# A change to a kernel

A Trainium2 kernel in raw Bass. Each change is traced through the code before it is run; then its result is given, and at the end why.

## The inputs

From the reference program:

~~~python
kernel_name = 'mk_xattn_seq_d1_seqx_r2_432b35'
~~~

The reference program's inputs, by name, type and shape:

~~~text
x: float32 [16, 256, 512]
ctx_1024: float32 [16, 256, 512]
fside_BxSx2_0: float32 [16, 256, 2]
fside_BxS2x2_0: float32 [16, 256, 2]
mask_BxS2_bf1: bool [16, 256]
L0_xattn_q_norm_g: float32 [512]
L0_xattn_q_norm_b: float32 [512]
L0_xattn_kv_norm_g: float32 [512]
L0_xattn_kv_norm_b: float32 [512]
L0_xattn_in_proj_w: float32 [1536, 512]
L0_xattn_in_proj_b: float32 [1536]
L0_xattn_out_proj_w: float32 [512, 512]
L0_xattn_out_proj_b: float32 [512]
L0_xattn_spatial_scale: float32 [16]
L0_xattn_spatial_offset: float32 [16]
L0_xattn_mlp_norm_g: float32 [512]
L0_xattn_mlp_norm_b: float32 [512]
L0_xattn_mlp_w1: float32 [2048, 512]
L0_xattn_mlp_b1: float32 [2048]
L0_xattn_mlp_w2: float32 [512, 2048]
L0_xattn_mlp_b2: float32 [512]
~~~

## The kernel

This version passes the check below. Parts that the changes do not touch are left out, as marked.

~~~python
from contextlib import ExitStack
import concourse.bass as bass
from concourse import mybir
F32 = mybir.dt.float32
F32R = mybir.dt.float32r
BF16 = mybir.dt.bfloat16
F16 = mybir.dt.float16
U8 = mybir.dt.uint8
ALU = mybir.AluOpType
ACT = mybir.ActivationFunctionType
P = 128
LN_EPS = 1e-05
P_SCALE = 2.0 ** 14
HI, LO = 0, 1
PASSES = ((HI, HI), (HI, LO), (LO, HI))
PV_PASSES = ((0, 0), (0, 1), (0, 2), (1, 0), (1, 1))
class Signal:
    def __init__(self, sem, step=1):
        self.sem, self.step, self.count = sem, step, 0
class Queue:
    def __init__(self):
        self.ops, self.seen = [], {}
    def wait(self, *marks):
        for mark in marks:
            if mark is None:
                continue
            signal, value = mark
            if self.seen.get(id(signal), 0) < value:
                self.seen[id(signal)] = value
                self.ops.append(lambda e, s=signal.sem, v=value: e.wait_ge(s, v))
    def do(self, make, signal=None):
        if signal is None:
            self.ops.append(make)
            return None
        signal.count += signal.step
        self.ops.append(lambda e, s=signal: make(e).then_inc(s.sem, s.step))
        return signal, signal.count
    def run(self, engine):
        for op in self.ops:
            op(engine)
def build_block(nc, x, ctx, tok_xy, q_xy, mask, w_qkv, w_o, w_1, w_2, cols, b_o, b_2, sp_scale, sp_offset, out, x1_dram):
    B, L, D = x.shape
    T = ctx.shape[1]
    H = sp_scale.shape[1]
    HD = D // H
    FF = w_1.shape[1]
    KT = D // P
    LC, TC = L // P, T // P
    HG, HPG = H // 4, 4
    MT = FF // P
    N_ITEMS = B * H
    GROUP_TOK = 512
    N_GROUPS = B * L // GROUP_TOK
    GT = GROUP_TOK // P
    SCORE_SCALE = float(HD) ** -0.5
    assert (L, T, D, HD, KT, HG) == (256, 256, 512, 32, 4, 4)
    es = ExitStack()
    with es:
        ARENA, ARENA_END = 16512, 229344
        at, top = {}, [ARENA]
        def sb(name, shape, dt, off=None):
            size = mybir.dt.size(dt)
            for n in shape[1:]:
                size *= n
            if off is None:
                off = top[0]
                top[0] += (size + 31) // 32 * 32
                assert top[0] <= ARENA_END, (name, top[0])
            at[name] = off
            return nc.alloc_sbuf_tensor_at(name, shape, dt, offset=off)
        ident = sb("ident", [P, P], F32)
        cols_sb = sb("cols", [P, cols.shape[1]], F32)
        scale_neg = sb("scale_neg", [P, H], F32)
        offset_sb = sb("offset", [P, H], F32)
        q_neg = sb("q_neg", [P, B * LC * 2], F32)
        gq = sb("gq", [P, KT], F32)
        bias_qkv = sb("bias_qkv", [P, 12], F32)
# ... lines 78 to 82 left out
        b_o_sb = sb("b_o", [P, D], F32)
        SOFT_RING, PT_RING, STACK_RING = 7, 6, 3
# ... lines 85 to 88 left out
        w_qkv_sb = sb("w_qkv_sb", [P, 2, KT, 3 * D], F32R)
        xT = sb("xT", [P, 2, 2, 2, KT, L], F32R)
        raw = sb("raw", [P, 4, D], F32)
        tok_rows = sb("tok_rows", [P, 2, T], F32)
        sq = sb("sq", [P, LC, T], F32)
        stack = sb("stack", [P, STACK_RING, HPG, 2, L], F32R)
        qk_parts = sb("qk_parts", [P, 3, 2, L], F32R)
        v_rest = sb("v_rest", [P, D], F32)
        soft = sb("soft", [P, SOFT_RING, LC, T], F32)
        pT = sb("pT", [P, PT_RING, 2, TC * L], F16)
        v_parts = sb("v_parts", [P, 2, TC, 3, D], BF16)
        dist = sb("dist", [P, 2, LC, T], F32)
        attnT = sb("attnT", [P, 2, 2, HG, L], F32R)
        w_o_sb = sb("w_o_sb", [P, 2, KT, D], F32R)
        mask_u8 = sb("mask_u8", [P, T], U8)
        mask_row = sb("mask_row", [P, 2, T], F32)
        CHUNKS, CHUNK = MT // 4, 4
        chunk_bytes = 2 * KT * CHUNK * P * 4
        w_1_sb = [sb(f"w_1_{c}", [P, 2, KT, CHUNK * P], F32R, at["w_qkv_sb"] + c * chunk_bytes) for c in range(CHUNKS)]
        w_2_at = (at["stack"] + chunk_bytes // 2, at["soft"], at["soft"] + chunk_bytes, at["w_o_sb"])
# ... lines 109 to 113 left out
        x1_g = [sb(f"x1_g{g}", [P, GT, D], F32, off) for g, off in enumerate((at["raw"], at["soft"] + 2 * chunk_bytes))]
# ... lines 115 to 122 left out
        def bank(name):
            return es.enter_context(nc.psum_tensor(name, [P, 512], F32))
        ps_s = [bank("ps_s0"), bank("ps_s1")]
        ps_pt = [bank("ps_pt0"), bank("ps_pt1")]
        ps_pv = bank("ps_pv")
        ps_tr = bank("ps_tr")
        ps_qk = bank("ps_qk")
        ps_vo = bank("ps_vo")
        def sig(name, step=1):
            return Signal(es.enter_context(nc.semaphore(name)), step)
        def dsig(name):
            return sig(name, 16)
        pe, act, dve, pool, sp = Queue(), Queue(), Queue(), Queue(), Queue()
        s_cols, s_small, s_bo = dsig("s_cols"), dsig("s_small"), dsig("s_bo")
        cols_in = sp.do(lambda e: e.dma_start(cols_sb[:], cols), s_cols)
        small_in = None
        for dst, src in ((scale_neg[:], sp_scale.to_broadcast([P, H])), (offset_sb[:], sp_offset.to_broadcast([P, H])),
                         (q_neg[:], q_xy)):
            small_in = sp.do(lambda e, d=dst, s=src: e.dma_start(d, s), s_small)
        bo_in = sp.do(lambda e: e.dma_start(b_o_sb[:], b_o.to_broadcast([P, D])), s_bo)
        G_Q, B_Q, G_KV, B_KV, B_IN, G_M, B_M, B_1 = 0, 4, 8, 12, 16, 28, 32, 36
        s_id, s_cst = sig("s_id"), sig("s_cst")
        pool.wait(pool.do(lambda e: e.memset(ident[:], 0.0), s_id))
        ident_done = pool.do(lambda e: e.affine_select(out=ident[:], in_=ident[:], compare_op=ALU.not_equal, fill=1.0,
                                                       base=0, pattern=[[-1, P]], channel_multiplier=1), s_id)
        pool.wait(ident_done)
        ones_done = pool.do(lambda e: e.memset(stack[96:97, :, :, 0, :].bitcast(F32), 1.0), s_id)
        pool.wait(ones_done)
        half_done = pool.do(lambda e: e.memset(neg_half[:], -0.5), s_id)
        dve.wait(cols_in, small_in)
        dve.do(lambda e: e.tensor_scalar(scale_neg[:], scale_neg[:], -1.0, None, ALU.mult), s_cst)
        gq_done = dve.do(lambda e: e.tensor_scalar(gq[:], cols_sb[:, G_Q:G_Q + KT], SCORE_SCALE, None, ALU.mult), s_cst)
        consts_done = dve.do(lambda e: e.tensor_scalar(q_neg[:], q_neg[:], -1.0, None, ALU.mult), s_cst)
        s_w = [dsig("s_w0"), dsig("s_w1")]
        s_w_hi, s_w_lo, s_bmm, s_bcol = sig("s_w_hi"), sig("s_w_lo"), sig("s_bmm"), sig("s_bcol")
        stages = (raw[:], soft[:, 0:4, :, :].rearrange("p a b c -> p a (b c)"))
        w_lo_done = {}
        bmm_done = None
        def weight_parts(sec, k):
            if sec < 3:
                return [w_qkv_sb[:, part, k, sec * D:(sec + 1) * D] for part in (HI, LO)]
            return [w_o_sb[:, part, k, :] for part in (HI, LO)]
        for sec in range(4):
            stage = stages[sec % 2]
            src = w_o if sec == 3 else w_qkv[:, sec * D:(sec + 1) * D]
            sp.wait(w_lo_done.get(sec - 2), bmm_done if sec >= 2 else None)
            w_in = sp.do(lambda e, d=stage, s=src.rearrange("(k p) n -> p k n", p=P): e.dma_start(d, s), s_w[sec % 2])
            if sec < 3:
                b_ln = B_Q if sec == 0 else B_KV
                pe.wait(w_in, cols_in)
                for m in range(KT):
                    for k in range(KT):
                        mm = lambda e, m=m, k=k, sec=sec, st=stage, b=b_ln: e.matmul(
                            ps_tr[:, sec * KT + m:sec * KT + m + 1], st[:, k, m * P:(m + 1) * P],
                            cols_sb[:, b + k:b + k + 1], start=(k == 0), stop=(k == KT - 1))
                        last = pe.do(mm, s_bmm if (m, k) == (KT - 1, KT - 1) else None)
                bmm_done = last
            act.wait(w_in, gq_done)
            dve.wait(w_in)
            for k in range(KT):
                hi, lo = weight_parts(sec, k)
                g = {0: gq[:, k:k + 1], 3: 1.0}.get(sec, cols_sb[:, G_KV + k:G_KV + k + 1])
                hi_done = act.do(lambda e, o=hi, i=stage[:, k, :], g=g: e.activation(o, i, ACT.Copy, scale=g), s_w_hi)
                dve.wait(hi_done, gq_done)
                w_lo_done[sec] = dve.do(lambda e, o=lo, i=stage[:, k, :], g=g, h=hi: e.scalar_tensor_tensor(
                    out=o, in0=i, scalar=g, in1=h.bitcast(F32), op0=ALU.mult, op1=ALU.subtract), s_w_lo)
        stage_free = (w_lo_done[3], w_lo_done[2], bmm_done)
        dve.wait(bmm_done)
        dve.wait(dve.do(lambda e: e.tensor_tensor(bias_qkv[:], ps_tr[:, 0:12], cols_sb[:, B_IN:B_IN + 12], ALU.add), s_bcol))
        bcol_done = dve.do(lambda e: e.tensor_scalar(bias_qkv[:, 0:KT], bias_qkv[:, 0:KT], SCORE_SCALE, None, ALU.mult), s_bcol)
        s_raw = [dsig(f"s_raw{i}") for i in range(4)]
        s_st, s_ag, s_ve, s_rs, s_ap = sig("s_st"), sig("s_ag"), sig("s_ve"), sig("s_rs"), sig("s_ap")
        s_xtr, s_xhi, s_xlo = sig("s_xtr"), sig("s_xhi"), sig("s_xlo")
        s_qk, s_qkhi, s_qklo = sig("s_qk"), sig("s_qkhi"), sig("s_qklo")
        s_stack = [dsig(f"s_stack{i}") for i in range(4)]
        s_v, s_va, s_vr, s_vb, s_vc = [sig(n) for n in ("s_v", "s_va", "s_vr", "s_vb", "s_vc")]
# ... lines 199 to 204 left out
        done = {}
        FIRST_USE = ("xlo_last", "qklo_last", "vo_free", "vc_last", "x1st_last", "gy_last")
        def got(*key):
            if key not in done and (key[0] in FIRST_USE or any(i < 0 for i in key[1:])):
                return None
            return done[key]
        CTX, X = 1, 0
        x_rows = x.rearrange("b (c p) d -> (b c) p d", p=P)
        c_rows = ctx.rearrange("b (c p) d -> (b c) p d", p=P)
        def load_tile(b, i):
            src = (x_rows if i < 2 else c_rows)[b * 2 + i % 2]
            sp.wait(got("xtr", b - 1, i), *(stage_free if b == 0 else ()))
            done["raw", b, i] = sp.do(lambda e: e.dma_start(raw[:, i, :], src), s_raw[i])
        def load_geometry(b):
            sp.wait(got("sq", b - 1))
            done["xy", b] = sp.do(lambda e, b=b: e.dma_start(
                tok_rows[:], tok_xy[b:b + 1].to_broadcast([P, 2, T])), s_xy)
            sp.wait(got("mrow_conv", b - 1))
            done["mask", b] = sp.do(lambda e, b=b: e.dma_start(mask_u8[96:97, :], mask[b:b + 1, :]), s_mu)
        def norm_stats(b, i):
            dve.wait(got("raw", b, i), got("ap", b - 1, i), got("rstd", b - 1, i // 2))
            st = dve.do(lambda e: e.bn_stats(stats[:, i, :], raw[:, i, :]), s_st)
            dve.wait(st)
            done["ag", b, i] = dve.do(lambda e: e.bn_aggr(mean_var[:, i, :], stats[:, i, :]), s_ag)
        def norm_eps(b, which):
            pair = slice(2 * which, 2 * which + 2)
            dve.wait(got("ag", b, 2 * which + 1), got("rstd", b - 1, which))
            done["ve", b, which] = dve.do(lambda e: e.tensor_scalar(
                var_eps[:, pair], mean_var[:, pair, 1], LN_EPS, None, ALU.add), s_ve)
        def norm_rstd(b, which):
            pair = slice(2 * which, 2 * which + 2)
            pool.wait(got("ve", b, which), half_done, got("ap", b - 1, 2 * which + 1))
            done["rstd", b, which] = pool.do(lambda e: e.tensor_tensor(rstd[:, pair], var_eps[:, pair], neg_half[:, pair], ALU.pow), s_rs)
        def norm_apply(b, i):
            dve.wait(got("rstd", b, i // 2))
            done["ap", b, i] = dve.do(lambda e: e.tensor_scalar(
                raw[:, i, :], raw[:, i, :], mean_var[:, i, 0:1], rstd[:, i:i + 1], ALU.subtract, ALU.mult), s_ap)
        def x_transpose(b, i):
            pe.wait(got("ap", b, i), got("xlo_last"), ident_done, bcol_done)
            for k in range(KT):
                tr = lambda e, i=i, k=k: e.transpose(ps_tr[:, k * P:(k + 1) * P], raw[:, i, k * P:(k + 1) * P], ident[:])
                last = pe.do(tr, s_xtr if k == KT - 1 else None)
            done["xtr", b, i] = last
# ... lines 248 to 255 left out
            done["xlo", b, i] = done["xlo_last",] = dve.do(lambda e, o=lo, s=src, h=hi: e.tensor_tensor(
                o, s, h.bitcast(F32), ALU.subtract), s_xlo)
        def qk_steps(G, which):
            b, hg = divmod(G, HG)
            ring = b % 2
            steps = []
            for k in range(KT):
                for wp, xp in PASSES:
                    first, last = (k, wp, xp) == (0, 0, 0), (k, wp, xp) == (KT - 1,) + PASSES[-1]
                    col = which * D + hg * P
                    mm = lambda e, k=k, wp=wp, xp=xp, f=first, l=last, c=col: e.matmul(
                        ps_qk[:, which * L:(which + 1) * L], w_qkv_sb[:, wp, k, c:c + P], xT[:, ring, which, xp, k, :], start=f, stop=l)
                    def step(mm=mm, f=first, l=last):
                        if f:
                            pe.wait(got("xlo", b, 2 * which + 1), got("qklo_last"), w_lo_done[1])
                        r = pe.do(mm, s_qk if l else None)
                        if l:
                            done["qk", G, which] = r
                    steps.append(step)
            return steps
        def qk_split(G):
# ... lines 277 to 280 left out
                his = slice(0, 2) if which else slice(1, 3)
                hi_of.append(qk_parts[:, his, which, :])
                lo_of.append(qk_parts[:, 2 if which else 0, which, :])
            act.wait(got("qk", G, 1), got("stack", G - 1), bcol_done)
            for which in range(2):
                twice = src[which].rearrange("p (o l) -> p o l", o=1).to_broadcast([P, 2, L])
                hi_done = act.do(lambda e, o=hi_of[which], i=twice, c=col[which]: e.activation(o, i, ACT.Identity, bias=c), s_qkhi)
            dve.wait(hi_done)
            for which in range(2):
                done["qklo", G] = done["qklo_last",] = dve.do(
# ... lines 291 to 302 left out
        def mask_steps(b):
            row, src = mask_row[96:97, b % 2, :], mask_u8[96:97, :]
            dve.wait(got("mask", b), got("stack", 4 * (b - 1) - 1))
            m1 = dve.do(lambda e: e.tensor_scalar(row, src, 0.0, -3.0e38, ALU.is_equal, ALU.mult), s_mrow)
            done["mrow_conv", b] = m1
            dve.wait(m1)
            done["mrow", b] = dve.do(lambda e: e.tensor_scalar(row, row, 3.0e38, None, ALU.mult), s_mrow)
        def v_steps(b, tt):
            ring = b % 2
            steps = []
            for k in range(KT):
                for xp, wp in PASSES:
                    first, last = (k, xp, wp) == (0, 0, 0), (k, xp, wp) == (KT - 1,) + PASSES[-1]
                    mm = lambda e, k=k, wp=wp, xp=xp, f=first, l=last: e.matmul(
                        ps_vo[:], xT[:, ring, 1, xp, k, tt * P:(tt + 1) * P], w_qkv_sb[:, wp, k, 2 * D:3 * D], start=f, stop=l)
                    def step(mm=mm, f=first, l=last):
                        if f:
                            pe.wait(got("xlo", b, 3), got("vo_free"), w_lo_done[2])
                        r = pe.do(mm, s_v if l else None)
                        if l:
                            done["vproj", b, tt] = r
                    steps.append(step)
            return steps
        def v_split(b, tt):
            first = v_parts[:, b % 2, tt, 0, :]
            act.wait(got("vproj", b, tt), got("pv", 4 * (b - 2) + 3))
            va = act.do(lambda e: e.activation(first, ps_vo[:], ACT.Copy), s_va)
            dve.wait(va, got("vc_last"))
            done["vr", b, tt] = done["vo_free",] = dve.do(lambda e: e.tensor_tensor(v_rest[:], ps_vo[:], first, ALU.subtract), s_vr)
        def v_second(b, tt):
            act.wait(got("vr", b, tt))
            done["vb", b, tt] = act.do(lambda e: e.activation(v_parts[:, b % 2, tt, 1, :], v_rest[:], ACT.Copy), s_vb)
        def v_third(b, tt):
            pool.wait(got("vb", b, tt))
            done["v", b, tt] = done["vc_last",] = pool.do(lambda e: e.tensor_tensor(
                v_parts[:, b % 2, tt, 2, :], v_rest[:], v_parts[:, b % 2, tt, 1, :], ALU.subtract), s_vc)
        def dist_square(b, c):
            act.wait(got("xy", b), consts_done, got("d2", b - 1), got("bias", H * (b - 1) - 1))
            for lc in range(LC):
                dst = (dist[:, b % 2, lc, :], sq[:, lc, :])[c]
                col = (b * LC + lc) * 2 + c
                done["sq", b] = act.do(lambda e, o=dst, q=col: e.activation(o, tok_rows[:, c, :], ACT.Square, bias=q_neg[:, q:q + 1]), s_sq)
        def dist_sum(b):
            dve.wait(got("sq", b))
            d = dist[:, b % 2, :, :]
            done["d2", b] = dve.do(lambda e: e.tensor_tensor(d, d, sq[:], ALU.add), s_d2)
        def dist_floor(b):
            dve.wait(got("d2", b))
            d = dist[:, b % 2, :, :]
            done["d2max", b] = dve.do(lambda e: e.tensor_scalar(d, d, 0.0, None, ALU.max), s_d2)
        def dist_sqrt(b):
            d = dist[:, b % 2, :, :]
            act.wait(got("d2max", b))
            done["dist", b] = act.do(lambda e: e.activation(d, d, ACT.Sqrt), s_dist)
        def bias_tile(i):
            b, h = divmod(i, H)
            pool.wait(got("dist", b), got("t", i - SOFT_RING), consts_done, *(stage_free if i < SOFT_RING else ()))
            done["bias", i] = pool.do(lambda e: e.tensor_scalar(
                soft[:, i % SOFT_RING, :, :], dist[:, b % 2, :, :], scale_neg[:, h:h + 1], offset_sb[:, h:h + 1], ALU.mult, ALU.add), s_bias)
        def scores(i):
            b, h = divmod(i, H)
            ring, j = (i // 4) % STACK_RING, i % 4
            pe.wait(got("stack", i // 4), got("max", i - 2))
            for lc in range(LC):
                mm = lambda e, lc=lc: e.matmul(ps_s[i % 2][:, lc * T:(lc + 1) * T], stack[0:97, ring, j, 0, lc * P:(lc + 1) * P],
                                               stack[0:97, ring, j, 1, :], start=True, stop=True)
                r = pe.do(mm, s_score if lc == LC - 1 else None)
            done["score", i] = r
        def score_max(i):
            dve.wait(got("score", i), got("bias", i), got("exp", i - SOFT_RING))
            for lc in range(LC):
                done["max", i] = done["max", i, lc] = dve.do(lambda e, lc=lc: e.tensor_tensor_reduce(
                    soft[:, i % SOFT_RING, lc, :], ps_s[i % 2][:, lc * T:(lc + 1) * T], soft[:, i % SOFT_RING, lc, :], -1.0, 3.0e38,
                    ALU.add, ALU.min, neg_max[:, i % SOFT_RING, lc:lc + 1]), s_max)
# ... lines 377 to 383 left out
        def inverse(i):
            dve.wait(got("exp", i), got("norm", i - SOFT_RING))
            done["inv", i] = dve.do(lambda e: e.reciprocal(row_inv[:, i % SOFT_RING, :], row_sum[:, i % SOFT_RING, :]), s_inv)
        def normalise(i):
            pool.wait(got("inv", i))
            for lc in range(LC):
                done["norm", i] = pool.do(lambda e, lc=lc: e.tensor_scalar(
                    soft[:, i % SOFT_RING, lc, :], soft[:, i % SOFT_RING, lc, :], row_inv[:, i % SOFT_RING, lc:lc + 1], P_SCALE, ALU.mult, ALU.mult), s_norm)
# ... lines 392 to 399 left out
        def p_parts(i):
            hi, lo = pT[:, i % PT_RING, 0, :], pT[:, i % PT_RING, 1, :]
            act.wait(got("t", i), got("pv", (i - PT_RING) // 4) if i >= PT_RING else None)
            hi_done = act.do(lambda e: e.activation(hi, ps_pt[i % 2][:], ACT.Copy), s_pthi)
            dve.wait(hi_done)
            done["ptlo", i] = dve.do(lambda e: e.tensor_tensor(lo, ps_pt[i % 2][:], hi, ALU.subtract), s_ptlo)
        ROUNDS = [(tc, pp, vp) for tc in range(TC) for pp, vp in PV_PASSES]
# ... lines 407 to 416 left out
            done["pv", G] = r
        def attn_scale(G):
            hg = G % HG
            dve.wait(got("pv", G), got("alo", G - 1), bcol_done)
            done["y", G] = dve.do(lambda e: e.tensor_scalar(
                attn_y[:], ps_pv[:, 0:L], 1.0 / P_SCALE, bias_qkv[:, 2 * KT + hg:2 * KT + hg + 1], ALU.mult, ALU.add), s_y)
        def attn_hi(G):
            b, hg = divmod(G, HG)
            act.wait(got("y", G), got("oproj", b - 2, 1))
            done["ahi", G] = act.do(lambda e: e.activation(attnT[:, b % 2, HI, hg, :], attn_y[:], ACT.Copy), s_ahi)
        def attn_lo(G):
            b, hg = divmod(G, HG)
            pool.wait(got("ahi", G))
            done["alo", G] = pool.do(lambda e: e.tensor_tensor(
                attnT[:, b % 2, LO, hg, :], attn_y[:], attnT[:, b % 2, HI, hg, :].bitcast(F32), ALU.subtract), s_alo)
        def o_steps(b, tt):
            steps = []
            for k in range(KT):
                for ap_, wp in PASSES:
                    first, last = (k, ap_, wp) == (0, 0, 0), (k, ap_, wp) == (KT - 1,) + PASSES[-1]
                    mm = lambda e, k=k, wp=wp, ap_=ap_, f=first, l=last: e.matmul(
                        ps_vo[:], attnT[:, b % 2, ap_, k, tt * P:(tt + 1) * P], w_o_sb[:, wp, k, :], start=f, stop=l)
                    def step(mm=mm, f=first, l=last):
                        if f:
                            pe.wait(got("alo", 4 * b + 3), got("vo_free"), w_lo_done[3])
                        r = pe.do(mm, s_o if l else None)
                        if l:
                            done["oproj", b, tt] = r
                    steps.append(step)
            return steps
        def load_residual(b, tt):
            sp.wait(got("x1st_last"))
            done["res", b, tt] = sp.do(lambda e: e.dma_start(x1_t[:], x_rows[b * 2 + tt]), s_res)
        def add_residual(b, tt):
            dve.wait(got("oproj", b, tt), got("res", b, tt))
            r = done["vo_free",] = dve.do(lambda e: e.tensor_tensor(x1_t[:], ps_vo[:], x1_t[:], ALU.add), s_x1)
            sp.wait(r)
            done["x1st", b, tt] = done["x1st_last",] = sp.do(lambda e: e.dma_start(x1_dram[b * 2 + tt], x1_t[:]), s_x1st)
        s_w1, s_w2 = [dsig(f"s_w1_{c}") for c in range(CHUNKS)], [dsig(f"s_w2_{c}") for c in range(CHUNKS)]
# ... lines 456 to 464 left out
        LAST_G, LAST_B, LAST_I = B * HG - 1, B - 1, B * H - 1
        def w1_load(c):
            sp.wait(got("qk", LAST_G, 1), got("vproj", LAST_B, 1))
            done["w1in", c] = sp.do(lambda e: e.dma_start(
                w_1_raw[c][:],
                w_1[:, c * CHUNK * P:(c + 1) * CHUNK * P].rearrange("(k p) n -> p k n", p=P)), s_w1[c])
        def w1_hi(c, k):
            act.wait(got("w1in", c))
            done["w1hi", c, k] = act.do(lambda e: e.activation(
                w_1_sb[c][:, HI, k, :], w_1_raw[c][:, k, :], ACT.Copy), s_w1hi)
        def w1_lo(c, k):
            dve.wait(got("w1hi", c, k))
            done["w1lo", c] = dve.do(lambda e: e.tensor_tensor(
                w_1_sb[c][:, LO, k, :], w_1_raw[c][:, k, :], w_1_sb[c][:, HI, k, :].bitcast(F32), ALU.subtract), s_w1lo)
        def w2_load(c):
            sp.wait(got(*(("score", LAST_I - HPG), ("pv", LAST_G), ("pv", LAST_G), ("oproj", LAST_B, 1))[c]))
            done["w2in", c] = sp.do(lambda e: e.dma_start(
                w_2_raw[c][:],
                w_2[c * CHUNK * P:(c + 1) * CHUNK * P, :].rearrange("(m p) n -> p m n", p=P)), s_w2[c])
# ... lines 484 to 491 left out
        def b2_load():
            sp.wait(got("bias", LAST_I))
            done["b2in",] = sp.do(lambda e: e.dma_start(b_2_sb[:], b_2.to_broadcast([P, D])), s_b2)
        def g_load(g):
            for i in range(GT):
                sp.wait(*[got("x1st", 2 * g + 1, tt) for tt in range(2)], got("gst", g - 2, i),
                        *(got("xtr", LAST_B, n) for n in range(4)) if g == 0 else (got("pv", LAST_G), got("bias", LAST_I)))
                done["gin", g, i] = sp.do(lambda e, i=i: e.dma_start(x1_g[g % 2][:, i, :], x1_dram[g * GT + i]), s_g[g % 2 * 4 + i])
        def g_bias(g, i):
            pool.wait(got("gin", g, i), bo_in)
            tile = x1_g[g % 2][:, i, :]
            done["gbo", g, i] = pool.do(lambda e: e.tensor_tensor(tile, tile, b_o_sb[:], ALU.add), s_gbo)
        def g_stats(g, i):
            dve.wait(got("gbo", g, i), *(got("gap", g - 1, n) for n in range(GT)), *(got("ap", LAST_B, n) for n in range(4)))
            st = dve.do(lambda e: e.bn_stats(stats[:, i, :], x1_g[g % 2][:, i, :]), s_gst)
            dve.wait(st)
            done["gag", g] = dve.do(lambda e: e.bn_aggr(mean_var[:, i, :], stats[:, i, :]), s_gag)
        def g_eps(g):
            dve.wait(got("gag", g), got("rstd", LAST_B, CTX), got("rstd", LAST_B, X))
            done["gve", g] = dve.do(lambda e: e.tensor_scalar(var_eps[:], mean_var[:, :, 1], LN_EPS, None, ALU.add), s_gve)
        def g_rstd(g):
            pool.wait(got("gve", g))
            done["grs", g] = pool.do(lambda e: e.tensor_tensor(rstd[:], var_eps[:], neg_half[:], ALU.pow), s_grs)
        def g_apply(g, i):
            prev = (g, i - 2) if i >= 2 else (g - 1, i + 2)
            dve.wait(got("grs", g), got("glo", *prev), got("sq", LAST_B), got("d2", LAST_B))
            done["gap", g, i] = dve.do(lambda e: e.tensor_scalar(
                x1_n[:, i % 2, :], x1_g[g % 2][:, i, :], mean_var[:, i, 0:1], rstd[:, i:i + 1], ALU.subtract, ALU.mult), s_gap)
        def g_transpose(g, i):
            bank = ps_tr if g == 0 else ps_pv
            pe.wait(got("gap", g, i), got("gy_last"), got("xlo_last"), got("y", LAST_G) if g else None)
            for k in range(KT):
                tr = lambda e, k=k: e.transpose(bank[:, k * P:(k + 1) * P], x1_n[:, i % 2, k * P:(k + 1) * P], ident[:])
                done["gtr", g, i] = pe.do(tr, s_gtr if k == KT - 1 else None)
# ... lines 526 to 540 left out
        def g_bias2(g, i):
            pool.wait(got("gap", g, i), got("b2in"))
            tile = x1_g[g % 2][:, i, :]
            done["xb", g, i] = pool.do(lambda e: e.tensor_tensor(tile, tile, b_2_sb[:], ALU.add), s_xb)
# ... lines 545 to 581 left out
        def mlp_side(s):
            g, m = divmod(s, MT)
            if g == 0:
                for c, first in ((2, 5), (3, 9)):
                    for k in (2 * (m - first), 2 * (m - first) + 1):
                        if 0 <= k < KT:
                            w1_hi(c, k)
                            w1_lo(c, k)
                if CHUNK < m:
                    w2_split(m - 1)
            if g == 1 and m == 0:
                w2_split(MT - 1)
            if 8 <= m < 12:
                g_bias2(g, m - 8)
            if g + 1 < N_GROUPS:
                if m == 4:
                    g_load(g + 1)
                if m in (6, 7):
                    g_bias(g + 1, 2 * (m - 6))
                    g_bias(g + 1, 2 * (m - 6) + 1)
                if m in (7, 8):
                    g_stats(g + 1, 2 * (m - 7))
                    g_stats(g + 1, 2 * (m - 7) + 1)
                if m == 9:
                    g_eps(g + 1)
                    g_rstd(g + 1)
                if m == 10:
                    g_apply(g + 1, 0)
                    g_apply(g + 1, 1)
                if 12 <= m < 14:
                    g_apply(g + 1, m - 10)
                if 11 <= m < 15:
                    g_transpose(g + 1, m - 11)
                    g_affine(g + 1, m - 11)
                    g_parts(g + 1, m - 11)
# ... lines 617 to 624 left out
                mlp_side(s)
        fill_vo, fill_qk = [], []
        ITEM, GROUP, BATCH = 1, HPG, H
        def fill(queue, n):
            for step in queue[:n]:
                step()
            del queue[:n]
        TILES = (2, 3, 0, 1)
        def tiles(first, step):
            return [(BATCH, first + 4 * n, lambda b, i=i: step(b, i)) for n, i in enumerate(TILES)]
        def halves(first, step, apart=4):
            return [(BATCH, first + apart * n, lambda b, n=n: step(b, n)) for n in range(2)]
        schedule = [
            (ITEM, -1, scores),
            (ITEM, 0, score_max),
            (ITEM, 2, inverse),
            (ITEM, 5, p_parts),
            (GROUP, -7, qk_split),
            (GROUP, -7, stack_copies),
            *halves(-10, v_split),
            *halves(30, add_residual),
            *tiles(-25, x_parts),
            (GROUP, 11, attn_scale),
            (ITEM, 1, exps),
            *halves(-9, v_second),
            (GROUP, 12, attn_hi),
            *tiles(-36, norm_stats),
            (BATCH, -31, lambda b: norm_eps(b, CTX)),
# ... lines 653 to 660 left out
            (BATCH, -2, dist_sqrt),
            (ITEM, 3, normalise),
            (ITEM, -1, bias_tile),
            *halves(-8, v_third),
            (GROUP, 12, attn_lo),
            (ITEM, 4, p_transpose),
            (GROUP, 9, attend),
            (GROUP, -10, lambda G: fill_qk.extend(qk_steps(G, 0) + qk_steps(G, 1))),
            *halves(-13, lambda b, tt: fill_vo.extend(v_steps(b, tt))),
            *halves(27, lambda b, tt: fill_vo.extend(o_steps(b, tt))),
            *tiles(-26, x_transpose),
            *tiles(-41, load_tile),
            (BATCH, -17, load_geometry),
            (BATCH, 20, lambda b: load_residual(b, 0)),
            (BATCH, 30, lambda b: load_residual(b, 1)),
        ]
        QK_FILL, VO_FILL = (6, 0, 12, 6), (5, 2, 0, 5)
        overlap = {}
        def once(slot, step, *args):
            overlap.setdefault(slot + N_ITEMS, []).append((step, args))
        once(-28, g_load, 0)
        for i in range(GT):
            once(-24 + i, g_bias, 0, i)
            once(-23 + i, g_stats, 0, i)
        once(-19, g_eps, 0)
        once(-18, g_rstd, 0)
        for i in range(GT):
            once((-17, -16, -9, -7)[i], g_apply, 0, i)
            once(-12 + 2 * i, g_transpose, 0, i)
            once(-11 + 2 * i, g_affine, 0, i)
            once(-10 + 2 * i, g_parts, 0, i)
        for c in range(CHUNKS):
            once(-11 + 2 * c, w1_load, c)
        for k in range(KT):
            for c in range(2):
                once(-7 + KT * c + k, w1_hi, c, k)
                once(-6 + KT * c + k, w1_lo, c, k)
        once(-4, w2_load, 0)
        for m in range(CHUNK):
            once(1 + m, w2_split, m)
        once(-2, mlp_up, 0)
        once(-1, mlp_up, 1)
        once(2, mlp_gelu, 0)
        once(2, mlp_gelu, 1)
        once(3, mlp_up, 2)
        once(3, mlp_gelu, 2)
        once(6, w2_load, 1)
        once(6, w2_load, 2)
        once(6, b2_load)
        once(18, w2_load, 3)
        FIRST_MLP_SLOT, FIRST_MLP_STEP = 5, 5
        LAST_SLOT = N_ITEMS - H + 35
        for slot in range(min(first for _, first, _ in schedule), LAST_SLOT):
            for every, first, step in schedule:
                k, rest = divmod(slot - first, every)
                if rest == 0 and 0 <= k < N_ITEMS // every:
                    step(k)
            for step, args in overlap.get(slot, ()):
                step(*args)
            fill(fill_qk, QK_FILL[slot % HPG])
            fill(fill_vo, VO_FILL[slot % HPG])
# ... lines 722 to 734 left out
def kernel(**inputs):
# ... lines 736 to 740 left out
    B, L, D = x.shape
    def columns(v):
        return v.reshape(-1, P).T
# ... lines 744 to 762 left out
    for name, v in lay.items():
        arrays[f"in_{name}"] = np.ascontiguousarray(v)
        aps.append(nc.dram_tensor(f"in_{name}", v.shape, mybir.dt.from_np(v.dtype), kind="ExternalInput").ap())
    out = nc.dram_tensor("out_0", x.shape, F32, kind="ExternalOutput").ap()
    x1 = nc.dram_tensor("x1_scratch", (B * L // P, P, D), F32).ap()
# ... lines 768 to 770 left out
~~~

## The check

Each version is built for the chip and then run in the instruction-level simulator with its race detector on. The run must end, and the outputs must be finite and agree with the reference within bounds. A version can fail by a data race, a semaphore race, a deadlock, NaN or inf, wrong values, a read of memory that it has not written, or a refusal by the build. The simulator fills memory that was never written with NaN and refuses most reads of bytes that still belong to an earlier tile.

## Change 1, to the kernel above

~~~diff
--- before.py
+++ after.py
@@ -102,6 +102,9 @@
         w_o_sb = sb("w_o_sb", [P, 2, KT, D], F32R)
         mask_u8 = sb("mask_u8", [P, T], U8)
         mask_row = sb("mask_row", [P, 2, T], F32)
+        w_stage = [sb(f"w_stage{i}", [P, KT, D], F32, off) for i, off in enumerate((at["attnT"], at["attnT"] + KT * D * 4, at["pT"]))]
+        bias_row = sb("bias_row", [P, 3, D], F32, at["v_parts"])
+        bias_w = sb("bias_w", [P, 3 * KT], F32, at["bias_row"] + 3 * D * 4)
         CHUNKS, CHUNK = MT // 4, 4
         chunk_bytes = 2 * KT * CHUNK * P * 4
         w_1_sb = [sb(f"w_1_{c}", [P, 2, KT, CHUNK * P], F32R, at["w_qkv_sb"] + c * chunk_bytes) for c in range(CHUNKS)]
@@ -135,13 +138,9 @@
         pe, act, dve, pool, sp = Queue(), Queue(), Queue(), Queue(), Queue()
         s_cols, s_small, s_bo = dsig("s_cols"), dsig("s_small"), dsig("s_bo")
         cols_in = sp.do(lambda e: e.dma_start(cols_sb[:], cols), s_cols)
-        small_in = None
-        for dst, src in ((scale_neg[:], sp_scale.to_broadcast([P, H])), (offset_sb[:], sp_offset.to_broadcast([P, H])),
-                         (q_neg[:], q_xy)):
-            small_in = sp.do(lambda e, d=dst, s=src: e.dma_start(d, s), s_small)
-        bo_in = sp.do(lambda e: e.dma_start(b_o_sb[:], b_o.to_broadcast([P, D])), s_bo)
         G_Q, B_Q, G_KV, B_KV, B_IN, G_M, B_M, B_1 = 0, 4, 8, 12, 16, 28, 32, 36
         s_id, s_cst = sig("s_id"), sig("s_cst")
+        SMALL = ((scale_neg[:], sp_scale.to_broadcast([P, H])), (offset_sb[:], sp_offset.to_broadcast([P, H])), (q_neg[:], q_xy))
         pool.wait(pool.do(lambda e: e.memset(ident[:], 0.0), s_id))
         ident_done = pool.do(lambda e: e.affine_select(out=ident[:], in_=ident[:], compare_op=ALU.not_equal, fill=1.0,
                                                        base=0, pattern=[[-1, P]], channel_multiplier=1), s_id)
@@ -149,47 +148,8 @@
         ones_done = pool.do(lambda e: e.memset(stack[96:97, :, :, 0, :].bitcast(F32), 1.0), s_id)
         pool.wait(ones_done)
         half_done = pool.do(lambda e: e.memset(neg_half[:], -0.5), s_id)
-        dve.wait(cols_in, small_in)
-        dve.do(lambda e: e.tensor_scalar(scale_neg[:], scale_neg[:], -1.0, None, ALU.mult), s_cst)
+        dve.wait(cols_in)
         gq_done = dve.do(lambda e: e.tensor_scalar(gq[:], cols_sb[:, G_Q:G_Q + KT], SCORE_SCALE, None, ALU.mult), s_cst)
-        consts_done = dve.do(lambda e: e.tensor_scalar(q_neg[:], q_neg[:], -1.0, None, ALU.mult), s_cst)
-        s_w = [dsig("s_w0"), dsig("s_w1")]
-        s_w_hi, s_w_lo, s_bmm, s_bcol = sig("s_w_hi"), sig("s_w_lo"), sig("s_bmm"), sig("s_bcol")
-        stages = (raw[:], soft[:, 0:4, :, :].rearrange("p a b c -> p a (b c)"))
-        w_lo_done = {}
-        bmm_done = None
-        def weight_parts(sec, k):
-            if sec < 3:
-                return [w_qkv_sb[:, part, k, sec * D:(sec + 1) * D] for part in (HI, LO)]
-            return [w_o_sb[:, part, k, :] for part in (HI, LO)]
-        for sec in range(4):
-            stage = stages[sec % 2]
-            src = w_o if sec == 3 else w_qkv[:, sec * D:(sec + 1) * D]
-            sp.wait(w_lo_done.get(sec - 2), bmm_done if sec >= 2 else None)
-            w_in = sp.do(lambda e, d=stage, s=src.rearrange("(k p) n -> p k n", p=P): e.dma_start(d, s), s_w[sec % 2])
-            if sec < 3:
-                b_ln = B_Q if sec == 0 else B_KV
-                pe.wait(w_in, cols_in)
-                for m in range(KT):
-                    for k in range(KT):
-                        mm = lambda e, m=m, k=k, sec=sec, st=stage, b=b_ln: e.matmul(
-                            ps_tr[:, sec * KT + m:sec * KT + m + 1], st[:, k, m * P:(m + 1) * P],
-                            cols_sb[:, b + k:b + k + 1], start=(k == 0), stop=(k == KT - 1))
-                        last = pe.do(mm, s_bmm if (m, k) == (KT - 1, KT - 1) else None)
-                bmm_done = last
-            act.wait(w_in, gq_done)
-            dve.wait(w_in)
-            for k in range(KT):
-                hi, lo = weight_parts(sec, k)
-                g = {0: gq[:, k:k + 1], 3: 1.0}.get(sec, cols_sb[:, G_KV + k:G_KV + k + 1])
-                hi_done = act.do(lambda e, o=hi, i=stage[:, k, :], g=g: e.activation(o, i, ACT.Copy, scale=g), s_w_hi)
-                dve.wait(hi_done, gq_done)
-                w_lo_done[sec] = dve.do(lambda e, o=lo, i=stage[:, k, :], g=g, h=hi: e.scalar_tensor_tensor(
-                    out=o, in0=i, scalar=g, in1=h.bitcast(F32), op0=ALU.mult, op1=ALU.subtract), s_w_lo)
-        stage_free = (w_lo_done[3], w_lo_done[2], bmm_done)
-        dve.wait(bmm_done)
-        dve.wait(dve.do(lambda e: e.tensor_tensor(bias_qkv[:], ps_tr[:, 0:12], cols_sb[:, B_IN:B_IN + 12], ALU.add), s_bcol))
-        bcol_done = dve.do(lambda e: e.tensor_scalar(bias_qkv[:, 0:KT], bias_qkv[:, 0:KT], SCORE_SCALE, None, ALU.mult), s_bcol)
         s_raw = [dsig(f"s_raw{i}") for i in range(4)]
         s_st, s_ag, s_ve, s_rs, s_ap = sig("s_st"), sig("s_ag"), sig("s_ve"), sig("s_rs"), sig("s_ap")
         s_xtr, s_xhi, s_xlo = sig("s_xtr"), sig("s_xhi"), sig("s_xlo")
@@ -211,9 +171,56 @@
         CTX, X = 1, 0
         x_rows = x.rearrange("b (c p) d -> (b c) p d", p=P)
         c_rows = ctx.rearrange("b (c p) d -> (b c) p d", p=P)
+        SEC_Q, SEC_K, SEC_V, SEC_O = range(4)
+        STAGE = {SEC_Q: 1, SEC_K: 0, SEC_V: 2, SEC_O: 0}
+        s_w = [dsig(f"s_w{sec}") for sec in range(4)]
+        s_w_hi, s_w_lo = sig("s_w_hi"), sig("s_w_lo")
+        s_brow, s_brow_sb, s_bcol_in, s_bcol = sig("s_brow"), sig("s_brow_sb"), dsig("s_bcol_in"), sig("s_bcol")
+        ps_brow = {SEC_Q: ps_s[0], SEC_K: ps_s[1], SEC_V: ps_pt[0]}
+        def small_load():
+            for dst, src in SMALL:
+                small_in = sp.do(lambda e, d=dst, s=src: e.dma_start(d, s), s_small)
+            done["bo",] = sp.do(lambda e: e.dma_start(b_o_sb[:], b_o.to_broadcast([P, D])), s_bo)
+            dve.wait(small_in)
+            dve.do(lambda e: e.tensor_scalar(scale_neg[:], scale_neg[:], -1.0, None, ALU.mult), s_cst)
+            done["small",] = dve.do(lambda e: e.tensor_scalar(q_neg[:], q_neg[:], -1.0, None, ALU.mult), s_cst)
+        def weight_load(sec):
+            src = w_o if sec == SEC_O else w_qkv[:, sec * D:(sec + 1) * D]
+            sp.wait(*(got("wlo", SEC_K), got("brow", SEC_K)) if sec == SEC_O else ())
+            done["win", sec] = sp.do(lambda e: e.dma_start(w_stage[STAGE[sec]][:], src.rearrange("(k p) n -> p k n", p=P)), s_w[sec])
+        def weight_bias(sec):
+            pe.wait(got("win", sec), cols_in)
+            b_ln = B_Q if sec == SEC_Q else B_KV
+            for k in range(KT):
+                mm = lambda e, k=k: e.matmul(
+                    ps_brow[sec][0:1, :], cols_sb[:, b_ln + k:b_ln + k + 1],
+                    w_stage[STAGE[sec]][:, k, :].rearrange("p (m q) -> p q m", m=KT), start=(k == 0), stop=(k == KT - 1))
+                done["brow", sec] = pe.do(mm, s_brow if k == KT - 1 else None)
+            act.wait(got("brow", sec))
+            row = bias_row[0:1, sec, :]
+            copied = act.do(lambda e: e.activation(row, ps_brow[sec][0:1, :], ACT.Copy), s_brow_sb)
+            sp.wait(copied)
+            done["bcol_in", sec] = sp.do(lambda e: e.dma_start(bias_w[:, sec * KT:(sec + 1) * KT], row), s_bcol_in)
+        def bias_column(sec):
+            part = slice(sec * KT, (sec + 1) * KT)
+            dve.wait(got("bcol_in", sec))
+            r = dve.do(lambda e: e.tensor_tensor(bias_qkv[:, part], bias_w[:, part], cols_sb[:, B_IN + sec * KT:B_IN + (sec + 1) * KT], ALU.add), s_bcol)
+            if sec == SEC_Q:
+                dve.wait(r)
+                r = dve.do(lambda e: e.tensor_scalar(bias_qkv[:, part], bias_qkv[:, part], SCORE_SCALE, None, ALU.mult), s_bcol)
+            done["bcol", sec] = r
+        def weight_split(sec, k):
+            raw_w = w_stage[STAGE[sec]][:, k, :]
+            hi, lo = [w_o_sb[:, part, k, :] if sec == SEC_O else w_qkv_sb[:, part, k, sec * D:(sec + 1) * D] for part in (HI, LO)]
+            g = {SEC_Q: gq[:, k:k + 1], SEC_O: 1.0}.get(sec, cols_sb[:, G_KV + k:G_KV + k + 1])
+            act.wait(got("win", sec), gq_done)
+            hi_done = act.do(lambda e: e.activation(hi, raw_w, ACT.Copy, scale=g), s_w_hi)
+            dve.wait(hi_done)
+            done["wlo", sec] = dve.do(lambda e: e.scalar_tensor_tensor(
+                out=lo, in0=raw_w, scalar=g, in1=hi.bitcast(F32), op0=ALU.mult, op1=ALU.subtract), s_w_lo)
         def load_tile(b, i):
             src = (x_rows if i < 2 else c_rows)[b * 2 + i % 2]
-            sp.wait(got("xtr", b - 1, i), *(stage_free if b == 0 else ()))
+            sp.wait(got("xtr", b - 1, i))
             done["raw", b, i] = sp.do(lambda e: e.dma_start(raw[:, i, :], src), s_raw[i])
         def load_geometry(b):
             sp.wait(got("sq", b - 1))
@@ -240,7 +247,7 @@
             done["ap", b, i] = dve.do(lambda e: e.tensor_scalar(
                 raw[:, i, :], raw[:, i, :], mean_var[:, i, 0:1], rstd[:, i:i + 1], ALU.subtract, ALU.mult), s_ap)
         def x_transpose(b, i):
-            pe.wait(got("ap", b, i), got("xlo_last"), ident_done, bcol_done)
+            pe.wait(got("ap", b, i), got("xlo_last"), ident_done)
             for k in range(KT):
                 tr = lambda e, i=i, k=k: e.transpose(ps_tr[:, k * P:(k + 1) * P], raw[:, i, k * P:(k + 1) * P], ident[:])
                 last = pe.do(tr, s_xtr if k == KT - 1 else None)
@@ -267,7 +274,7 @@
                         ps_qk[:, which * L:(which + 1) * L], w_qkv_sb[:, wp, k, c:c + P], xT[:, ring, which, xp, k, :], start=f, stop=l)
                     def step(mm=mm, f=first, l=last):
                         if f:
-                            pe.wait(got("xlo", b, 2 * which + 1), got("qklo_last"), w_lo_done[1])
+                            pe.wait(got("xlo", b, 2 * which + 1), got("qklo_last"), got("wlo", SEC_Q), got("wlo", SEC_K))
                         r = pe.do(mm, s_qk if l else None)
                         if l:
                             done["qk", G, which] = r
@@ -281,7 +288,7 @@
                 his = slice(0, 2) if which else slice(1, 3)
                 hi_of.append(qk_parts[:, his, which, :])
                 lo_of.append(qk_parts[:, 2 if which else 0, which, :])
-            act.wait(got("qk", G, 1), got("stack", G - 1), bcol_done)
+            act.wait(got("qk", G, 1), got("stack", G - 1), got("bcol", SEC_Q), got("bcol", SEC_K))
             for which in range(2):
                 twice = src[which].rearrange("p (o l) -> p o l", o=1).to_broadcast([P, 2, L])
                 hi_done = act.do(lambda e, o=hi_of[which], i=twice, c=col[which]: e.activation(o, i, ACT.Identity, bias=c), s_qkhi)
@@ -317,7 +324,7 @@
                         ps_vo[:], xT[:, ring, 1, xp, k, tt * P:(tt + 1) * P], w_qkv_sb[:, wp, k, 2 * D:3 * D], start=f, stop=l)
                     def step(mm=mm, f=first, l=last):
                         if f:
-                            pe.wait(got("xlo", b, 3), got("vo_free"), w_lo_done[2])
+                            pe.wait(got("xlo", b, 3), got("vo_free"), got("wlo", SEC_V))
                         r = pe.do(mm, s_v if l else None)
                         if l:
                             done["vproj", b, tt] = r
@@ -325,7 +332,7 @@
             return steps
         def v_split(b, tt):
             first = v_parts[:, b % 2, tt, 0, :]
-            act.wait(got("vproj", b, tt), got("pv", 4 * (b - 2) + 3))
+            act.wait(got("vproj", b, tt), got("pv", 4 * (b - 2) + 3), got(*(("bcol_in", SEC_V), ("bcol", SEC_V))[b]) if b < 2 else None)
             va = act.do(lambda e: e.activation(first, ps_vo[:], ACT.Copy), s_va)
             dve.wait(va, got("vc_last"))
             done["vr", b, tt] = done["vo_free",] = dve.do(lambda e: e.tensor_tensor(v_rest[:], ps_vo[:], first, ALU.subtract), s_vr)
@@ -337,7 +344,7 @@
             done["v", b, tt] = done["vc_last",] = pool.do(lambda e: e.tensor_tensor(
                 v_parts[:, b % 2, tt, 2, :], v_rest[:], v_parts[:, b % 2, tt, 1, :], ALU.subtract), s_vc)
         def dist_square(b, c):
-            act.wait(got("xy", b), consts_done, got("d2", b - 1), got("bias", H * (b - 1) - 1))
+            act.wait(got("xy", b), got("small"), got("d2", b - 1), got("bias", H * (b - 1) - 1))
             for lc in range(LC):
                 dst = (dist[:, b % 2, lc, :], sq[:, lc, :])[c]
                 col = (b * LC + lc) * 2 + c
@@ -356,7 +363,7 @@
             done["dist", b] = act.do(lambda e: e.activation(d, d, ACT.Sqrt), s_dist)
         def bias_tile(i):
             b, h = divmod(i, H)
-            pool.wait(got("dist", b), got("t", i - SOFT_RING), consts_done, *(stage_free if i < SOFT_RING else ()))
+            pool.wait(got("dist", b), got("t", i - SOFT_RING), got("small"))
             done["bias", i] = pool.do(lambda e: e.tensor_scalar(
                 soft[:, i % SOFT_RING, :, :], dist[:, b % 2, :, :], scale_neg[:, h:h + 1], offset_sb[:, h:h + 1], ALU.mult, ALU.add), s_bias)
         def scores(i):
@@ -417,7 +424,7 @@
             done["pv", G] = r
         def attn_scale(G):
             hg = G % HG
-            dve.wait(got("pv", G), got("alo", G - 1), bcol_done)
+            dve.wait(got("pv", G), got("alo", G - 1), got("bcol", SEC_V))
             done["y", G] = dve.do(lambda e: e.tensor_scalar(
                 attn_y[:], ps_pv[:, 0:L], 1.0 / P_SCALE, bias_qkv[:, 2 * KT + hg:2 * KT + hg + 1], ALU.mult, ALU.add), s_y)
         def attn_hi(G):
@@ -438,7 +445,7 @@
                         ps_vo[:], attnT[:, b % 2, ap_, k, tt * P:(tt + 1) * P], w_o_sb[:, wp, k, :], start=f, stop=l)
                     def step(mm=mm, f=first, l=last):
                         if f:
-                            pe.wait(got("alo", 4 * b + 3), got("vo_free"), w_lo_done[3])
+                            pe.wait(got("alo", 4 * b + 3), got("vo_free"), got("wlo", SEC_O))
                         r = pe.do(mm, s_o if l else None)
                         if l:
                             done["oproj", b, tt] = r
@@ -498,7 +505,7 @@
                         *(got("xtr", LAST_B, n) for n in range(4)) if g == 0 else (got("pv", LAST_G), got("bias", LAST_I)))
                 done["gin", g, i] = sp.do(lambda e, i=i: e.dma_start(x1_g[g % 2][:, i, :], x1_dram[g * GT + i]), s_g[g % 2 * 4 + i])
         def g_bias(g, i):
-            pool.wait(got("gin", g, i), bo_in)
+            pool.wait(got("gin", g, i), got("bo"))
             tile = x1_g[g % 2][:, i, :]
             done["gbo", g, i] = pool.do(lambda e: e.tensor_tensor(tile, tile, b_o_sb[:], ALU.add), s_gbo)
         def g_stats(g, i):
@@ -625,6 +632,8 @@
                 mlp_side(s)
         fill_vo, fill_qk = [], []
         ITEM, GROUP, BATCH = 1, HPG, H
+        def v_fill(b, tt):
+            fill_vo.extend(v_steps(b, tt))
         def fill(queue, n):
             for step in queue[:n]:
                 step()
@@ -634,6 +643,8 @@
             return [(BATCH, first + 4 * n, lambda b, i=i: step(b, i)) for n, i in enumerate(TILES)]
         def halves(first, step, apart=4):
             return [(BATCH, first + apart * n, lambda b, n=n: step(b, n)) for n in range(2)]
+        def v_halves(first, step):
+            return [(BATCH, first + 4 * n, lambda b, n=n: step(b, n) if b else None) for n in range(2)]
         schedule = [
             (ITEM, -1, scores),
             (ITEM, 0, score_max),
@@ -641,12 +652,12 @@
             (ITEM, 5, p_parts),
             (GROUP, -7, qk_split),
             (GROUP, -7, stack_copies),
-            *halves(-10, v_split),
+            *v_halves(-10, v_split),
             *halves(30, add_residual),
             *tiles(-25, x_parts),
             (GROUP, 11, attn_scale),
             (ITEM, 1, exps),
-            *halves(-9, v_second),
+            *v_halves(-9, v_second),
             (GROUP, 12, attn_hi),
             *tiles(-36, norm_stats),
             (BATCH, -31, lambda b: norm_eps(b, CTX)),
@@ -661,12 +672,12 @@
             (BATCH, -2, dist_sqrt),
             (ITEM, 3, normalise),
             (ITEM, -1, bias_tile),
-            *halves(-8, v_third),
+            *v_halves(-8, v_third),
             (GROUP, 12, attn_lo),
             (ITEM, 4, p_transpose),
             (GROUP, 9, attend),
             (GROUP, -10, lambda G: fill_qk.extend(qk_steps(G, 0) + qk_steps(G, 1))),
-            *halves(-13, lambda b, tt: fill_vo.extend(v_steps(b, tt))),
+            *v_halves(-13, v_fill),
             *halves(27, lambda b, tt: fill_vo.extend(o_steps(b, tt))),
             *tiles(-26, x_transpose),
             *tiles(-41, load_tile),
@@ -675,47 +686,67 @@
             (BATCH, 30, lambda b: load_residual(b, 1)),
         ]
         QK_FILL, VO_FILL = (6, 0, 12, 6), (5, 2, 0, 5)
-        overlap = {}
+        single = {}
         def once(slot, step, *args):
-            overlap.setdefault(slot + N_ITEMS, []).append((step, args))
-        once(-28, g_load, 0)
+            single.setdefault(slot, []).append((step, args))
+        FIRST_SLOT = -41
+        once(-29, weight_load, SEC_K)
+        once(-29, small_load)
+        once(-28, weight_load, SEC_Q)
+        once(-19, weight_load, SEC_V)
+        once(-12, weight_load, SEC_O)
+        once(-22, weight_bias, SEC_K)
+        once(-14, weight_bias, SEC_Q)
+        once(-7, weight_bias, SEC_V)
+        once(-12, bias_column, SEC_K)
+        once(-8, bias_column, SEC_Q)
+        once(5, bias_column, SEC_V)
+        for k in range(KT):
+            once(-24 + k, weight_split, SEC_K, k)
+            once(-20 + k, weight_split, SEC_Q, k)
+            once(-9 + k, weight_split, SEC_V, k)
+            once(-4 + k, weight_split, SEC_O, k)
+        for tt in range(TC):
+            for slot, step in ((-5, v_fill), (-2, v_split), (-1, v_second), (0, v_third)):
+                once(slot + 4 * tt, step, 0, tt)
+        once(N_ITEMS - 28, g_load, 0)
         for i in range(GT):
-            once(-24 + i, g_bias, 0, i)
-            once(-23 + i, g_stats, 0, i)
-        once(-19, g_eps, 0)
-        once(-18, g_rstd, 0)
+            once(N_ITEMS - 24 + i, g_bias, 0, i)
+            once(N_ITEMS - 23 + i, g_stats, 0, i)
+        once(N_ITEMS - 19, g_eps, 0)
+        once(N_ITEMS - 18, g_rstd, 0)
         for i in range(GT):
-            once((-17, -16, -9, -7)[i], g_apply, 0, i)
-            once(-12 + 2 * i, g_transpose, 0, i)
-            once(-11 + 2 * i, g_affine, 0, i)
-            once(-10 + 2 * i, g_parts, 0, i)
+            once(N_ITEMS + (-17, -16, -9, -7)[i], g_apply, 0, i)
+            once(N_ITEMS - 12 + 2 * i, g_transpose, 0, i)
+            once(N_ITEMS - 11 + 2 * i, g_affine, 0, i)
+            once(N_ITEMS - 10 + 2 * i, g_parts, 0, i)
         for c in range(CHUNKS):
-            once(-11 + 2 * c, w1_load, c)
+            once(N_ITEMS - 11 + 2 * c, w1_load, c)
         for k in range(KT):
             for c in range(2):
-                once(-7 + KT * c + k, w1_hi, c, k)
-                once(-6 + KT * c + k, w1_lo, c, k)
-        once(-4, w2_load, 0)
+                once(N_ITEMS - 7 + KT * c + k, w1_hi, c, k)
+                once(N_ITEMS - 6 + KT * c + k, w1_lo, c, k)
+        once(N_ITEMS - 4, w2_load, 0)
         for m in range(CHUNK):
-            once(1 + m, w2_split, m)
-        once(-2, mlp_up, 0)
-        once(-1, mlp_up, 1)
-        once(2, mlp_gelu, 0)
-        once(2, mlp_gelu, 1)
-        once(3, mlp_up, 2)
-        once(3, mlp_gelu, 2)
-        once(6, w2_load, 1)
-        once(6, w2_load, 2)
-        once(6, b2_load)
-        once(18, w2_load, 3)
+            once(N_ITEMS + 1 + m, w2_split, m)
+        once(N_ITEMS - 2, mlp_up, 0)
+        once(N_ITEMS - 1, mlp_up, 1)
+        once(N_ITEMS + 2, mlp_gelu, 0)
+        once(N_ITEMS + 2, mlp_gelu, 1)
+        once(N_ITEMS + 3, mlp_up, 2)
+        once(N_ITEMS + 3, mlp_gelu, 2)
+        once(N_ITEMS + 6, w2_load, 1)
+        once(N_ITEMS + 6, w2_load, 2)
+        once(N_ITEMS + 6, b2_load)
+        once(N_ITEMS + 18, w2_load, 3)
         FIRST_MLP_SLOT, FIRST_MLP_STEP = 5, 5
         LAST_SLOT = N_ITEMS - H + 35
-        for slot in range(min(first for _, first, _ in schedule), LAST_SLOT):
+        for slot in range(FIRST_SLOT, LAST_SLOT):
             for every, first, step in schedule:
                 k, rest = divmod(slot - first, every)
                 if rest == 0 and 0 <= k < N_ITEMS // every:
                     step(k)
-            for step, args in overlap.get(slot, ()):
+            for step, args in single.get(slot, ()):
                 step(*args)
             fill(fill_qk, QK_FILL[slot % HPG])
             fill(fill_vo, VO_FILL[slot % HPG])
~~~

### Trace

1. The diff in order.
 - Arena: `w_stage` 0, 1 over `attnT`, 2 over `pT`; `bias_row`, `bias_w` over `v_parts`.
 - Preamble: the small loads and the whole weight loop leave the front; `dve.wait(cols_in)` stays.
 - New functions `small_load`, `weight_load`, `weight_bias`, `bias_column`, `weight_split`; semaphores `s_w[4]`, `s_brow`, `s_brow_sb`, `s_bcol_in`, `s_bcol`; rows in `ps_s[0]`, `ps_s[1]`, `ps_pt[0]`.
 - Waits change, mostly to `got(...)`, in `load_tile`, `x_transpose`, `qk_steps`, `qk_split`, `v_steps`, `v_split`, `dist_square`, `bias_tile`, `attn_scale`, `o_steps`, `g_bias`.
 - Schedule: batch 0's v work moves to `once` slots; `overlap` becomes `single` with absolute slots, from slot -41.

2. Space. `attnT` is 2·2·4·256·4 = 16384 bytes and each stage 4·512·4 = 8192, so two fit exactly. `pT` is 6·2·512·2 = 12288 and holds one. `v_parts` is 2·2·3·512·2 = 12288; `bias_row` takes 6144 and `bias_w` 48. No arena growth.

3. Do the `got` keys exist when asked? `qk_steps` first runs at slot -10; `wlo` K is made at -24..-21 and Q at -20..-17. `qk_split` at -7 wants `bcol` K (-12) and Q (-8). V: `wlo` at -9..-6, steps queued at -5. With `VO_FILL` by slot%4, slots -5, -4, -3 issue 5+5+2 = 12 steps, so `vproj` exists at -2; for tt=1 slots -1, 0, 1 issue 12, ready for slot 2. `v_split` wants `bcol_in` V (made at -7), and for b=1 `bcol` V (slot 5). `weight_load` O at -12 wants `wlo` K and `brow` K (-22). `small` and `bo` are made at -29. All present.

4. Stage reuse. Does O's load overwrite K too soon? `sp.wait(*(got("wlo", SEC_K), got("brow", SEC_K))...)` covers DVE and PE, and the last `wlo` follows `hi_done` on ACT. `attnT` is first written by `attn_hi` at slot 12, on ACT after O's ACT reads, and waiting `y`, which DVE produces after its last O `wlo`; the DVE counter chain closes that. Stage 1's PE read is covered because ACT waited `brow` Q. Stage 2 against `p_parts(0)` at slot 5: ACT waited `brow` V itself, and `t` follows `norm`, `inv` on DVE, after V's `wlo`; `p_transpose` is partly unseen, so this rests on its transposing the normalised tile.

5. `v_parts`. `v_split(0,0)` writes bytes 0..1023, where Q's row lies. ACT has waited `bcol` Q and K through `qk_split` at -7, and `bcol_in` V in `v_split`. `bias_w` at offset 6144 is in the b=1 half; its first ACT writer waits `bcol` V, which on DVE comes after Q's and K's reads. Covered.

6. PSUM. The copy of `ps_s` rows by ACT precedes `qk_split` on ACT, and `scores` waits `stack`, downstream of that. `ps_pt[0]` is next written at slot 4, with V's copy at -7 feeding `bcol_in` V, which `v_split` waits. The left-out lines of `stack_copies` hide part of the first chain, though its mark comes from the split parts.

7. Bias values. The moving view `"p (m q) -> p q m"` gives row index q·4+m = column m·128+q. The DMA of 512 elements into `bias_w[:, sec*4:sec*4+4]` puts element q·4+m at partition q, column m, matching the old columns. Out is [1,512] fp32, one bank, 1 stationary column. The source shape [1,512] differs from [128,4] with equal counts; the printed code does not show whether the builder minds.

8. Now the semaphore `s_bcol_in`: one `dsig`, step 16, shared by three DMAs. Creation order is K at -22 (mark 16), Q at -14 (mark 32), V at -7 (mark 48). DVE's waits are `dve.wait(got("bcol_in", sec))`: K at slot -12 for 16, Q at -8 for 32, V at 5 for 48. Can Q's DMA be in flight while DVE still waits for 16? Right before Q's `dma_start`, SP waits `copied`, the ACT copy of Q's row, which follows `brow` Q, which follows `win` Q. The sole wait on K's mark is at slot -12, emitted on DVE after Q's DMA was emitted. No wait observes `s_bcol_in` before slot -12.

9. So no wait on `s_bcol_in` itself orders the two DMAs. The Trainium skill's DMA page says that completion is not FIFO per issuing engine and that a wait for 16·(k+1) can pass on increments of the next DMA, and asks for one semaphore per in-flight slot. Unless something else orders the two, the wait for 16 can be met by a mix of K's and Q's increments, after which DVE could read `bias_w[:, 4:8]` without K having landed.

10. Does the same hold for Q against V? V's DMA waits for ACT's copy at -7. In slot -7 the schedule list runs before `single`, so `qk_split(0)` puts `act.wait(... got("bcol", SEC_Q) ...)` ahead of V's copy on ACT. `bcol` Q follows DVE's wait for 32. V is therefore ordered after it; only for the K/Q pair is there no such wait on `s_bcol_in`.

11. Compare other shared DMA semaphores. `s_small` has three DMAs but is waited only at 48, the total. `s_w` is now one per section. `s_raw[i]` reuse is gated by `xtr`, after the load was consumed. `s_x1st` stores: the next residual load waits `x1st_last`. These stay sound; `s_bcol_in` is the odd one in that K's mark is waited only after Q's DMA is issued.

12. Removed waits: `bcol_done` in `x_transpose` guarded `ps_tr`, which the bias no longer uses; `stage_free` guarded `raw` and `soft`, no longer stages. `gq` for DVE's split is covered through ACT's `gq_done` then `hi_done`.

13. Weighing. Space, keys, aliasing and bias layout trace clean on the printed lines. The K wait at 16 on `s_bcol_in`, with Q's DMA unordered and already issued in program order, is a structural semaphore race present on every build; timing (8 slots apart) would probably give right values, but the detector judges ordering. The lesser doubt is the [1,512] to [128,4] DMA shape. The forecast is a semaphore race.

Verdict before the run: it fails with a semaphore race (chance of passing: 24 in 100).

### Result

The version passed the check.

## Why change 1 passed

A near version failed with a data race:

~~~text
RaceCondition: Single-core race (core 0)
WRITE(v_parts_75) without proper synchronization with prior op READ(bias_w_85) which is DVE instruction #110, but this WRITE is only synchronized with DVE instructions through #97.
Prior Instruction I-4764 : DVE TensorTensor wait:S[s_bcol_in]>=48 out=[dt.float32@bias_qkv_55_set+8:[[12, 128], [1, 4]]] in=[dt.float32@bias_w_85_set+8:[[12, 128], [1, 4]], dt.float32@cols_50_set+24:[[52, 128], [1, 4]]] op=AluOpType.add  update:S[s_bcol]++1
[cut]
~~~

From that version to this one:

~~~diff
--- before.py
+++ after.py
@@ -333,5 +333,5 @@
         def v_split(b, tt):
             first = v_parts[:, b % 2, tt, 0, :]
-            act.wait(got("vproj", b, tt), got("pv", 4 * (b - 2) + 3), got("bcol_in", SEC_V) if b == 0 else None)
+            act.wait(got("vproj", b, tt), got("pv", 4 * (b - 2) + 3), got(*(("bcol_in", SEC_V), ("bcol", SEC_V))[b]) if b < 2 else None)
             va = act.do(lambda e: e.activation(first, ps_vo[:], ACT.Copy), s_va)
             dve.wait(va, got("vc_last"))
~~~

The version is most easily broken where `bias_w` is laid over `v_parts`. One `b % 2` half of `v_parts` is 2·3·512·2 = 6144 bytes, and `bias_w` starts at `at["bias_row"] + 3 * D * 4`, which is also 6144. Its 48 bytes are therefore the first bytes of the b=1 half, the ones `v_split(1, 0)` writes on ACT through `v_parts[:, b % 2, tt, 0, :]`. The last reader is DVE's `tensor_tensor` in `bias_column(SEC_V)`.

For b=1 the changed line selects `("bcol", SEC_V)`, the mark of that read, set at slot 5. With H = 16, `v_split(1, 0)` comes at slot 6, so the key exists. For b=0 it selects `("bcol_in", SEC_V)`, which covers the DMA's read of V's `bias_row`.

The near version waited only for b=0. Its message names the READ of `bias_w_85` as DVE #110, with `S[s_bcol_in]>=48` and output `+8`, so it is section V. The WRITE to `v_parts_75` was ordered only through #97; its instruction is not named, but it is likely `v_split(1, 0)`.

The rule, from the message, is that an overlapping write must be ordered after the earlier read.

The trace in hindsight. Step 13 went wrong: it forecast a semaphore race, and none was reported. Steps 8 and 9, on which it rests, have K's wait right, for 16 on `s_bcol_in`, but missed an order: SP queues `load_tile(1, 3)` behind K's bias DMA, DVE waits `raw` (1, 3) before it makes `ap` (0, 1), and PE waits that before `brow` Q; by the DMA page each engine's increment lands only after its earlier writes, so Q's DMA was not unordered. Step 13 then assumed that "the detector judges ordering" by the DMA page's rule. The run reported nothing on this pair. No printed line states how the checker treats two DMAs issued from SP on one semaphore, so the code alone could not settle that; the step should have kept the chip rule and the checker's rule apart. An increment that a wait did not count is safe when it is ordered after the wait or after the increments that the wait counted, and it races only when it is ordered after neither. As no race was reported, the checker presumably found one of these orders for Q's increments, likely the one through `raw` (1, 3). On a chip the hazard of an early wait stands by that page only for DMAs that nothing orders; not run.

Step 7's doubt about the [1, 512] to [128, 4] copy also closed: it built and gave right values. Step 5 did reach the decisive risk and closed it with the right wait.

To carry over. When staging buffers are laid over a ring used later, find for each ring half the last reader of the staged bytes on every engine, and check that the half's first writer waits for that reader's mark or for a later mark that follows it. Keep a chip rule on shared DMA semaphores apart from a forecast of what the checker reports.
